# A change to a kernel

A Trainium2 kernel in raw Bass. Each change is traced through the code before it is run; then its result is given, and at the end why.

## The inputs

The reference program's inputs, by name, type and shape:

~~~text
x: float32 [4, 256, 256]
ctx_2048: float32 [4, 256, 256]
L0_ffn_gate_w: float32 [64, 256]
L0_ffn_e_bias: float32 [64]
L0_ffn_gate_proj: float32 [64, 176, 256]
L0_ffn_up_proj: float32 [64, 176, 256]
L0_ffn_down_proj: float32 [64, 256, 176]
L0_ffn_shared_gate_w: float32 [352, 256]
L0_ffn_shared_up_w: float32 [352, 256]
L0_ffn_shared_down_w: float32 [256, 352]
~~~

## The kernel

This version passes the check below. Parts that the changes do not touch are left out, as marked.

~~~python
import concourse.bass as bass
from concourse import mybir
from contextlib import ExitStack
def xattn_moe_kernel(
    nc: bass.Bass,
    x: bass.AP,
    ctx_kn: bass.AP,
    gate_kn: bass.AP,
    e_bias: bass.AP,
    w_gu: bass.AP,
    w_down: bass.AP,
    ws_gu: bass.AP,
    ws_down: bass.AP,
    xfw: bass.AP,
    planes: bass.AP,
    out: bass.AP,
):
    fp32, fp32r, bf16, fp16, i32 = mybir.dt.float32, mybir.dt.float32r, mybir.dt.bfloat16, mybir.dt.float16, mybir.dt.int32
    ALU = mybir.AluOpType
    ACT = mybir.ActivationFunctionType
    X = mybir.AxisListType.X
    P = 128
    T, H = x.shape
    BATCH = ctx_kn.shape[0]
    E = gate_kn.shape[1]
    I = w_down.shape[1]
    GU = 2 * I
    C = T // P
    CPB = C // BATCH
    HC = C // 2
    KB = H // P
    TOPK, NGROUP, TOPG = 8, 8, 4
    GSZ = E // NGROUP
    ROW = H + 2 * E
    LN_EPS, FP8_MAX, ACT_EPS, W_EPS, SCALE = 1e-5, 448.0, 1e-4, 1e-6, 2.5
    I0 = I // 2
    IS = ws_down.shape[0]
    SW = [min(P, IS - a) for a in range(0, IS, P)]
    NS = len(SW)
    TH = T // 2
    assert E & (E - 1) == 0
    assert I0 <= P and I % 2 == 0
    MAX_SLOTS = (T * TOPK + E * (P - 1)) // P
    R = 4
    LAST = 4
    EARLY = 4
    CL = C // LAST
    BLOCK = 8
    QUADS = -(-MAX_SLOTS // R)
    AHEAD = R + 2
    COLS = max(R * QUADS + AHEAD, R * (QUADS + 1) + 3)
    HALF = 127.0 / 256.0
    ROUND = 1.5 * 2.0 ** 23
    NOWHERE = 2.0 ** 20
    ctx = ExitStack()
    with ctx:
        def sb(name, shape, dt=fp32):
            return ctx.enter_context(nc.sbuf_tensor(name, shape, dt))
        def sem(name):
            return ctx.enter_context(nc.semaphore(name))
# ... lines 61 to 109 left out
        HALF_C = BATCH * KB * H // 2
# ... lines 111 to 132 left out
        cnt = sb("cnt", [E, 1])
        ntl = sb("ntl", [E, 1])
        ntl_bf = sb("ntl_bf", [E, P], bf16)
        nh_bf = sb("nh_bf", [E, 2], bf16)
        has = sb("has", [E, 1])
        base = sb("base", [P, E])
        cum_col = sb("cum_col", [E, 2])
        pos = sb("pos", [P, C, E])
        pos8 = sb("pos8", [P, C, 8])
        posj = sb("posj", [P, C, 8])
        posp = sb("posp", [P, C, 8])
        posj_h = sb("posj_h", [P, C, 8], fp16)
        posp_h = sb("posp_h", [P, C, 8], fp16)
        iota_k = sb("iota_k", [P, COLS, TOPK], fp16)
        oh_p = xc[:, 0:C * P * TOPK // 2].bitcast(fp16).rearrange("p (c q k) -> p c q k", c=C, k=TOPK)
        oh_s = early[:, 0:C * 8 * COLS // 2].bitcast(fp16).rearrange("p (c j k) -> p c j k", c=C, k=TOPK)
        oh_j_f = sb("oh_j_f", [P, C * COLS * TOPK // 2])
        oh_j = oh_j_f[:, :].bitcast(fp16).rearrange("p (c j k) -> p c j k", c=C, k=TOPK)
        slot_ge = sb("slot_ge", [E, COLS])
        used_ge = sb("used_ge", [E, E + 1])
        padv = sb("padv", [P, COLS])
        idx_tab = sb("idx_tab", [P, COLS], i32)
        slot_tab = sb("slot_tab", [1, 2], i32)
        nth_tab = sb("nth_tab", [1, COLS], i32)
        quad_tab = sb("quad_tab", [1, QUADS + 1, 2, R], i32)
        used_tab = sb("used_tab", [1, E + 1], i32)
        first_tab = sb("first_tab", [1, E + 1], i32)
        sizes = sb("sizes", [1, 2], i32)
        quads_f = sb("quads_f", [1, 2])
        last_used = sb("last_used", [1, 1])
        s_silu = early[:, 3 * C * H - 2 * TH:3 * C * H].rearrange("p (b t) -> p b t", b=2)
        s_up = early_q[:, :].rearrange("p (b t) -> p b t", b=2)
        s_int = sb("s_int", [P, 2 * NS, TH])
        gu_ring = early_c[:, 0:R * KB * GU].rearrange("p (r n) -> p r n", r=R)
        d_ring = sb("d_ring", [I0, R, 2, H])
        rows = sb("rows", [P, R, ROW])
        wcol = sb("wcol", [P, 2 * R])
        gidx = sb("gidx", [P, R], i32)
        sidx = sb("sidx", [P, 2 * R], i32)
        r_hi = sb("r_hi", [P, 2, KB, P], fp32r)
        r_lo = sb("r_lo", [P, 2, KB, P], fp32r)
        gu_hi = sb("gu_hi", [P, 2, KB * GU], fp32r)
        gu_lo = sb("gu_lo", [P, 2, KB * GU], fp32r)
        silu = early_t[:, 0:2 * I].rearrange("p (b i) -> p b i", b=2)
        inter = early_t[:, 2 * I:4 * I].rearrange("p (b i) -> p b i", b=2)
        iT = early_c[0:I0, R * KB * GU:R * KB * GU + 4 * P].rearrange("p (b s t) -> p b s t", b=2, s=2)
        y = early_cq[:, :].rearrange("p (r h) -> p r h", r=R)
        PLANE = C * H
        homes = [(early, 3), (xc, 2), (oh_j_f, 2), (early_c, 1)]
        back = [home[:, n * PLANE:(n + 1) * PLANE].rearrange("p (c h) -> p c h", c=C) for home, count in homes for n in range(count)]
        bank = [ctx.enter_context(nc.psum_tensor(f"bank{b}", [P, 512], fp32)) for b in range(8)]
        XT, GB, IT, OB = bank[0:2], bank[2:4], bank[4:6], bank[6:8]
        ld_x = [sem(f"ld_x{h}") for h in range(2)]
        ld_c, ld_gate, ld_bias, ld_sh = (sem(n) for n in ("ld_c", "ld_gate", "ld_bias", "ld_sh"))
        cqs_ok, dqq_ok, qs_ok, qv_ok = (sem(n) for n in ("cqs_ok", "dqq_ok", "qs_ok", "qv_ok"))
        made = sem("made")
        dve = sem("dve")
        ln_var, ln_std = sem("ln_var"), sem("ln_std")
        camax_ok, camaxT_ok, cmx_v, cmx_ok, cbc_ok = (sem(n) for n in ("camax_ok", "camaxT_ok", "cmx_v", "cmx_ok", "cbc_ok"))
        cv_ok, cm_ok, cq_ok, t_ok, tx_ok = (sem(n) for n in ("cv_ok", "cm_ok", "cq_ok", "t_ok", "tx_ok"))
        xq_ok, xqT_ps, xqT_ok, att_ps, att_used = (sem(n) for n in ("xq_ok", "xqT_ps", "xqT_ok", "att_ps", "att_used"))
        xf_ok, xfT_ps, xfT_ok, logit_ps, score_ok = (sem(n) for n in ("xf_ok", "xfT_ps", "xfT_ok", "logit_ps", "score_ok"))
        mask_ok, cnt_ps, ntl_ok, cum_ps = (sem(n) for n in ("mask_ok", "cnt_ps", "ntl_ok", "cum_ps"))
        ohs_ok, ohj_ok, ohp_ok = (sem(n) for n in ("ohs_ok", "ohj_ok", "ohp_ok"))
        tab_ps, ge_ok, slot_ps, regs_ok, tabs_ok = (sem(n) for n in ("tab_ps", "ge_ok", "slot_ps", "regs_ok", "tabs_ok"))
        rows_st, cw_ok, zero_ok = sem("rows_st"), sem("cw_ok"), sem("zero_ok")
        tail_ps = sem("tail_ps")
        sh_gu, sh_act, sh_up, sh_int = (sem(n) for n in ("sh_gu", "sh_act", "sh_up", "sh_int"))
        row_in = [sem(f"row_in{r}") for r in range(R)]
        gu_in = [sem(f"gu_in{r}") for r in range(R)]
        d_in = [sem(f"d_in{r}") for r in range(R)]
        y_st = [sem(f"y_st{r}") for r in range(R)]
        maskT_ps, maskT_ok, rank_ps, rank_free = (sem(n) for n in ("maskT_ps", "maskT_ok", "rank_ps", "rank_free"))
        pool_go = sem("pool_go")
        gu_there, down_there = sem("gu_there"), sem("down_there")
        wcol_ok = sem("wcol_ok")
        gidx_ok = sem("gidx_ok")
        rhi_ok, ghi_ok, glo_ok = sem("rhi_ok"), sem("ghi_ok"), sem("glo_ok")
        rT_ps, rT_ok, gu_ps, silu_ok, inter_ok, iT_ps, iT_ok, out_ps, y_ok = (
            sem(n) for n in ("rT_ps", "rT_ok", "gu_ps", "silu_ok", "inter_ok", "iT_ps", "iT_ok", "out_ps", "y_ok"))
        back_in = [sem(f"back_in{k}") for k in range(TOPK - 1)]
        final_in = [sem(f"final_in{a}") for a in range(LAST)]
        top_ok, top_ps, max_ok, max_ps, ranks_ok = (sem(n) for n in ("top_ok", "top_ps", "max_ok", "max_ps", "ranks_ok"))
        y_sum, done = sem("y_sum"), sem("done")
        block = ctx.enter_context(nc.Block())
        def chunks(dram, cols=None):
            return dram[0:T, 0:(cols or dram.shape[1])].rearrange("(c p) h -> p c h", p=P)
        ATT_BUFFER = [0, 1, 2, 0, 1, 0, 1, 0]
        ATT_BANKS = [(4, 6), (5, 7), (0, 1)]
        ATT_AFTER = {c: max(d for d in range(c) if ATT_BUFFER[d] == ATT_BUFFER[c])
                     for c in range(C) if ATT_BUFFER[c] in ATT_BUFFER[:c]}
        MADE = 17
        def loop_over_quads(eng, quads, quad):
            with eng.Fori(0, QUADS, BLOCK) as first:
                with eng.If(first < quads):
                    with eng.Fori(first, first + BLOCK, 2) as pair:
                        for n in range(2):
                            i = (pair + n).with_bounds(min_val=0, max_val=QUADS - 1)
                            with eng.If(i < quads):
                                quad(i, n)
        def load_gu(eng, e, r):
            eng.dma_start(gu_ring[:, r, :], w_gu[bass.ds(e, 1), :, :].rearrange("a p n -> (a p) n")).then_inc(gu_in[r], 16)
        def load_down(eng, e, r):
            eng.dma_start(d_ring[:, r, :, :], w_down[bass.ds(e, 1), :, :].rearrange("a (s p) h -> p (a s) h", p=I0)).then_inc(d_in[r], 16)
        def quads_of(eng):
            return eng.value_load(sizes[0:1, 0:1], min_val=1, max_val=QUADS)
        SLOT_ROWS = [(0, COLS), (COLS, COLS), (2 * COLS, E + 1), (2 * COLS + E + 1, E + 1)]
        def gather(pool, r):
            pool.wait_ge(rows_st, 32)
            pool.sem_inc(pool_go, 1)
            pool.indirect_dma_start(
                out=rows[:, r, :], out_offset=None, in_=xfw,
                in_offset=bass.IndirectOffsetOnAxis(ap=gidx[:, r:r + 1], axis=0),
                bounds_check=T - 1, oob_is_err=False).then_inc(row_in[r], 16)
        def rows_high(act, b):
            act.activation(r_hi[:, b, :, :], XT[b][:, 0:H].rearrange("p (k t) -> p k t", k=KB), ACT.Copy).then_inc(rhi_ok, 1)
        def number(eng, register):
            return eng.snap(register, min_val=0, max_val=E - 1)
        def four_registers(eng, name):
            return [eng.alloc_register(f"{name}{r}") for r in range(R)]
        def load_quad(eng, registers, quad, numbers_only=False):
            part = quad_tab[0:1, bass.ds(quad, 1), (1 if numbers_only else 0):2, :]
            eng.load(registers, part.rearrange("p q a r -> p (q a r)"))
        def weights_high(act, nth, b):
            act.activation(gu_hi[:, b:b + 1, :], gu_ring[:, bass.ds(nth % R, 1), :], ACT.Copy).then_inc(ghi_ok, 1)
        def weights_low(v, nth, b, count):
            v.wait_ge(ghi_ok, count)
            v.tensor_tensor(gu_lo[:, b:b + 1, :], gu_ring[:, bass.ds(nth % R, 1), :], gu_hi[:, b:b + 1, :].bitcast(fp32),
                            ALU.subtract).then_inc(glo_ok, 1)
        def rows_low(v, b, count):
            v.wait_ge(rhi_ok, count)
            v.tensor_tensor(r_lo[:, b, :, :], XT[b][:, 0:H].rearrange("p (k t) -> p k t", k=KB), r_hi[:, b, :, :].bitcast(fp32),
                            ALU.subtract).then_inc(rT_ok, 1)
        def copy_weight(v, e, r, place, slot):
            v.tensor_tensor(sidx[:, place:place + 1], rows[:, r, bass.ds(e + (H + E), 1)], padv[:, slot], ALU.add)
            v.tensor_copy(wcol[:, place:place + 1], rows[:, r, bass.ds(e + H, 1)]).then_inc(wcol_ok, 1)
        def combine(v, r, count):
            v.wait_ge(silu_ok, count)
            b = r % 2
            v.tensor_tensor(inter[:, b, :], silu[:, b, :], GB[b][:, I:GU], ALU.mult).then_inc(inter_ok, 1)
        def shared_gate(act, u):
            act.wait_ge(sh_gu, u + 1)
            if u >= 2:
                act.wait_ge(sh_int, u - 1)
            w = SW[u % NS]
            act.activation(s_silu[0:w, u % 2, :], bank[2 + 2 * (u % 2)][0:w, :], ACT.Silu).then_inc(sh_act, 1)
            act.activation(s_up[0:w, u % 2, :], bank[3 + 2 * (u % 2)][0:w, :], ACT.Copy).then_inc(sh_up, 1)
        @block.sync
        def _(sp):
            for h in range(2):
                sp.dma_start(x_sb[:, h * HC:(h + 1) * HC, :],
                             x[h * HC * P:(h + 1) * HC * P, :].rearrange("(c p) n -> p c n", p=P)).then_inc(ld_x[h], 16)
            sp.dma_start(c_sb[:, :, :], ctx_kn.rearrange("b (k p) n -> p (b k) n", p=P)).then_inc(ld_c, 16)
            sp.dma_start(gate_sb[:, :, :], gate_kn.rearrange("(k p) e -> p k e", p=P)).then_inc(ld_gate, 16)
            sp.dma_start(bias_sb[:, :], e_bias.partition_broadcast(P)).then_inc(ld_bias, 16)
            sp.dma_start(sgu_sb[:, :, :], ws_gu).then_inc(ld_sh, 16)
            full = IS // P * P
            sp.dma_start(sd_sb[:, 0:IS // P, :], ws_down[0:full, :].rearrange("(s p) h -> p s h", p=P)).then_inc(ld_sh, 16)
            sp.dma_start(sd_sb[0:IS - full, IS // P, :], ws_down[full:IS, :]).then_inc(ld_sh, 16)
            sp.wait_ge(xf_ok, C)
            sp.dma_start(chunks(xfw, H), xf[:, :, :]).then_inc(rows_st, 16)
            sp.wait_ge(cw_ok, 2)
            sp.dma_start(xfw[0:T, H:ROW].rearrange("(c p) h -> p c h", p=P), cwd[:, :, :, :].rearrange("p c a e -> p c (a e)")).then_inc(rows_st, 16)
            sp.wait_ge(regs_ok, 1)
            def used_expert(n):
                return sp.value_load(used_tab[0:1, bass.ds(n, 1)], min_val=0, max_val=E - 1)
            def first_slot(n):
                return sp.value_load(first_tab[0:1, bass.ds(n, 1)], min_val=1, max_val=MAX_SLOTS)
            def announce(loaded, place, loads, there):
                sp.wait_ge(loaded[place], loads * 16)
                sp.sem_inc(there, 1)
            experts = [used_expert(r) for r in range(3)]
            for r in range(3):
                load_gu(sp, experts[r], r)
            announce(gu_in, 0, 1, gu_there)
            experts.append(used_expert(3))
            load_down(sp, experts[0], 0)
            announce(gu_in, 1, 1, gu_there)
            load_gu(sp, experts[3], 3)
            load_down(sp, experts[1], 1)
            announce(gu_in, 2, 1, gu_there)
            announce(d_in, 0, 1, down_there)
            load_down(sp, experts[2], 2)
            announce(gu_in, 3, 1, gu_there)
            announce(d_in, 1, 1, down_there)
            load_down(sp, experts[3], 3)
            announce(d_in, 2, 1, down_there)
            e, first = used_expert(R), first_slot(1)
            rings = sp.value_load(sizes[0:1, 1:2], min_val=0, max_val=E // R - 1)
            quads = quads_of(sp)
            sp.wait_ge(glo_ok, first)
            load_gu(sp, e, 0)
            with sp.Fori(0, E // R - 1) as i:
                with sp.If(i < rings):
                    e, first = used_expert(i * R + R), first_slot(i * R + 1)
                    for r in range(R):
                        e_next, first_next = used_expert(i * R + (R + r + 1)), first_slot(i * R + (r + 2))
                        sp.wait_ge(glo_ok, first_next)
                        load_gu(sp, e_next, (r + 1) % R)
                        announce(gu_in, r, i + 2, gu_there)
                        sp.wait_ge(out_ps, first)
                        load_down(sp, e, r)
                        announce(d_in, (r - 1) % R, i + (1 if r == 0 else 2), down_there)
                        e, first = e_next, first_next
            announce(gu_in, 0, rings + 2, gu_there)
            announce(d_in, R - 1, rings + 1, down_there)
            def plane(k, c0, c1):
                return planes[k * T + c0 * P:k * T + c1 * P, :].rearrange("(c p) h -> p c h", p=P)
            sp.wait_ge(ranks_ok, 1)
            sp.wait_ge(sh_int, 2 * NS)
            for k in range(TOPK - 1):
                stored = sp.value_load(rank_tab[0:1, TOPK - 1 - k:TOPK - k], min_val=32, max_val=16 * QUADS + 16)
                for r in range(R):
                    sp.wait_ge(y_st[r], stored)
                if k == EARLY:
                    sp.wait_ge(y_st[1], quads * 16 + 16)
                sp.dma_start(back[k], plane(k, 0, C)).then_inc(back_in[k], 16)
            for r in range(R):
                sp.wait_ge(y_st[r], quads * 16 + 16)
            sp.wait_ge(glo_ok, quads * R + 3)
            for a in range(LAST):
                sp.dma_start(back[TOPK - 1][:, a * CL:(a + 1) * CL, :], plane(TOPK - 1, a * CL, (a + 1) * CL)).then_inc(final_in[a], 16)
            for a in range(LAST):
                sp.wait_ge(y_sum, a + 1)
                sp.dma_start(chunks(out)[:, a * CL:(a + 1) * CL, :], back[TOPK - 1][:, a * CL:(a + 1) * CL, :]).then_inc(done, 16)
            sp.wait_ge(done, 16 * LAST)
        @block.gpsimd
        def _(pool):
            steps = [0]
            def step(ins):
                steps[0] += 1
                ins.then_inc(made, 1)
            def cut(t, pattern, mult, op, fill):
                pool.affine_select(out=t, in_=t, compare_op=op, fill=fill, base=0, pattern=pattern,
                                   channel_multiplier=mult).then_inc(made, 1)
                steps[0] += 1
            step(pool.memset(ident[:, :], 0.0))
            step(pool.memset(ident_bf[:, :], 0.0))
            step(pool.memset(tri_bf[:, :], 1.0))
            step(pool.memset(trie_bf[:, :, :], 1.0))
            step(pool.memset(tie[:, :, :], 1.0))
            step(pool.memset(ones_bf[:, :], 1.0))
            step(pool.memset(ones_f[:, :], 1.0))
            step(pool.memset(rows[:, :, :], 0.0))
            pool.wait_ge(made, steps[0])
            cut(ident[:, :], [[-1, P]], 1, ALU.not_equal, 1.0)
            cut(ident_bf[:, :], [[-1, P]], 1, ALU.not_equal, 1.0)
            cut(tri_bf[:, :], [[1, P]], -1, ALU.is_gt, 0.0)
            cut(trie_bf[:, :, :], [[-1, 2], [1, E]], -1, ALU.is_ge, 0.0)
            cut(tie[:, :, :], [[1, NGROUP], [-1, NGROUP]], 0, ALU.is_gt, 0.0)
            step(pool.iota(iota_row[:, :], pattern=[[1, COLS]], base=0, channel_multiplier=0,
                           allow_small_or_imprecise_dtypes=True))
            step(pool.iota(iota_k[:, :, :], pattern=[[1, COLS], [0, TOPK]], base=0, channel_multiplier=0,
                           allow_small_or_imprecise_dtypes=True))
            step(pool.iota(token1[:, :], pattern=[[P, C]], base=1, channel_multiplier=1,
                           allow_small_or_imprecise_dtypes=True))
            step(pool.iota(token0[:, :], pattern=[[P, C]], base=0, channel_multiplier=1,
                           allow_small_or_imprecise_dtypes=True))
            assert steps[0] == MADE
# ... lines 392 to 397 left out
            def shared_product(u):
                pool.wait_ge(sh_act, u + 1)
                pool.wait_ge(sh_up, u + 1)
                w = SW[u % NS]
                pool.tensor_tensor(s_int[0:w, u, :], s_silu[0:w, u % 2, :], s_up[0:w, u % 2, :], ALU.mult).then_inc(sh_int, 1)
# ... lines 403 to 410 left out
            for u in range(NS + 1, 2 * NS):
                shared_product(u)
            quads = quads_of(pool)
            def quad(i, odd):
                for r in range(R):
                    pool.wait_ge(wcol_ok, i * R + (r + 3))
                    pool.wait_ge(gidx_ok, i * R + (r + AHEAD + 1))
                    gather(pool, (r + 2) % R)
                    pool.wait_ge(y_ok, i * R + (r + 1))
                    pool.sem_inc(pool_go, 1)
                    place = odd * R + r
                    pool.indirect_dma_start(
                        out=planes, out_offset=bass.IndirectOffsetOnAxis(ap=sidx[:, place:place + 1], axis=0),
                        in_=y[:, r, :], in_offset=None, bounds_check=TOPK * T - 1, oob_is_err=False).then_inc(y_st[r], 16)
            loop_over_quads(pool, quads, quad)
            for r in range(R):
                pool.wait_ge(row_in[r], quads * 16 + (32 if r < 2 else 16))
        @block.scalar
        def _(act):
# ... lines 430 to 433 left out
            for s in range(C * KB):
                a, n = s // KB, s % KB
                act.activation(cv[:, s * P:(s + 1) * P], c_sb[:, a, n * P:(n + 1) * P], ACT.Copy,
                               scale=cqs[:, s:s + 1]).then_inc(cv_ok, 1)
            act.wait_ge(qs_ok, 2)
            for s in range(C, C * KB):
                c, k = s // KB, s % KB
                act.activation(qv[:, s * P:(s + 1) * P], ln[:, c, k * P:(k + 1) * P], ACT.Copy,
                               scale=qs[:, s:s + 1]).then_inc(qv_ok, 1)
            def second_root(h):
                act.wait_ge(ln_var, 2 + h)
                act.activation(std[:, h * HC:(h + 1) * HC], var_e[:, h * HC:(h + 1) * HC], ACT.Sqrt).then_inc(ln_std, 1)
            for h in range(2):
                act.wait_ge(xqT_ps, h + 1)
                act.activation(xqT[:, h * HC:(h + 1) * HC, :, :], bank[2 + h][:, :].bitcast(bf16).rearrange(
                    "p (c k t) -> p c k t", c=HC, k=KB), ACT.Copy).then_inc(xqT_ok, 1)
                act.wait_ge(dqq_ok, CPB)
                for c in range(h * HC, (h + 1) * HC):
# ... lines 452 to 455 left out
                    for n in range(KB):
                        act.activation(att[:, b, n * P:(n + 1) * P], bank[ATT_BANKS[b][0]][:, n * P:(n + 1) * P], ACT.Copy,
                                       scale=dqq[:, c, 0, n:n + 1]).then_inc(t_ok, 1)
                    if c == HC + 1:
                        second_root(0)
            for h in range(2):
                for b in range(h * HC // 2, (h + 1) * HC // 2):
                    act.wait_ge(xfT_ps, b + 1)
                    act.activation(xfT[:, :, 2 * b * P:(2 * b + 2) * P].rearrange("p k (c t) -> p c k t", t=P),
                                   bank[b % 2][:, :].rearrange("p (c k t) -> p c k t", c=2, k=KB), ACT.Copy).then_inc(xfT_ok, 1)
                if h == 0:
                    second_root(1)
# ... lines 468 to 472 left out
            for h in range(2):
                act.wait_ge(maskT_ps, h + 1)
                act.activation(maskT[:, h * TH:(h + 1) * TH], bank[0][0:E, 0:TH], ACT.Copy).then_inc(maskT_ok, 1)
            for c in range(C):
                act.wait_ge(ohs_ok, c + 1)
                act.activation(oh_j[:, c, :, :], oh_s[:, c, :, :], ACT.Copy,
                               scale=token1[:, c:c + 1]).then_inc(ohj_ok, 1)
            act.wait_ge(regs_ok, 1)
            quads = quads_of(act)
            nths, first_nths = four_registers(act, "act_nth"), four_registers(act, "act_first_nth")
            load_quad(act, nths, 0, numbers_only=True)
            act.load(first_nths, nth_tab[0:1, 0:R])
            for f in range(2):
                nth = number(act, first_nths[f])
                act.wait_ge(gu_there, (nth & (E - 1)) + 1)
                weights_high(act, nth, f)
            shared_gate(act, NS + 1)
            for f in range(2):
                act.wait_ge(rT_ps, f + 1)
                rows_high(act, f)
            shared_gate(act, 2 * NS - 1)
            act.wait_ge(gu_ps, 1)
            act.activation(silu[:, 0, :], GB[0][:, 0:I], ACT.Silu).then_inc(silu_ok, 1)
            nth = number(act, first_nths[2])
            act.wait_ge(gu_there, (nth & (E - 1)) + 1)
            weights_high(act, nth, 0)
            def quad(i, odd):
                for r in range(R):
                    act.wait_ge(iT_ps, i * R + (r + 1))
                    act.activation(iT[:, r % 2, :, :], IT[r % 2][0:I0, 0:2 * P].rearrange("p (s t) -> p s t", s=2),
                                   ACT.Copy).then_inc(iT_ok, 1)
                    act.wait_ge(rT_ps, i * R + (r + 3))
                    rows_high(act, r % 2)
                    nth = number(act, nths[r])
                    if r == R - 1:
                        load_quad(act, nths, i + 1, numbers_only=True)
                    act.wait_ge(gu_there, (nth & (E - 1)) + 1)
                    act.wait_ge(gu_ps, i * R + (r + 2))
                    act.activation(silu[:, (r + 1) % 2, :], GB[(r + 1) % 2][:, 0:I], ACT.Silu).then_inc(silu_ok, 1)
                    weights_high(act, nth, (r + 1) % 2)
                    act.wait_ge(y_st[r], i * 16 + 16)
                    act.wait_ge(out_ps, i * R + (r + 1))
                    place = odd * R + r
                    act.activation(y[:, r, :], OB[r % 2][:, 0:H], ACT.Copy, scale=wcol[:, place:place + 1]).then_inc(y_ok, 1)
            loop_over_quads(act, quads, quad)
        @block.vector
        def _(v):
            made_by = [0]
            def step(ins):
                made_by[0] += 1
                ins.then_inc(dve, 1)
            def settle():
                v.wait_ge(dve, made_by[0])
            def norm_stats(src, c0, c1):
                for c in range(c0, c1):
                    step(v.bn_stats(stats[:, c, :], src[:, c, :]))
                settle()
                for c in range(c0, c1):
                    step(v.bn_aggr(mv[:, c, :], stats[:, c, :]))
                settle()
                v.tensor_scalar(var_e[:, c0:c1], mv[:, c0:c1, 1], LN_EPS, None, ALU.add).then_inc(ln_var, 1)
            def norm_rstd(c0, c1, n):
                cs = slice(c0, c1)
                v.wait_ge(ln_var, n)
                v.wait_ge(ln_std, n)
                step(v.reciprocal(rstd[:, cs], std[:, cs]))
                settle()
                step(v.tensor_tensor(nt[:, cs], rstd[:, cs], rstd[:, cs], ALU.mult))
                settle()
                step(v.scalar_tensor_tensor(nt[:, cs], nt[:, cs], -0.5, var_e[:, cs], ALU.mult, ALU.mult))
                settle()
                step(v.scalar_tensor_tensor(rstd[:, cs], nt[:, cs], 1.5, rstd[:, cs], ALU.add, ALU.mult))
                settle()
            def normalise(dst, src, c):
                return v.tensor_scalar(dst[:, c, :], src[:, c, :], mv[:, c, 0:1], rstd[:, c:c + 1],
                                       ALU.subtract, ALU.mult)
            def magnitude(to, of):
                step(v.tensor_scalar(to.bitcast(i32), of.bitcast(i32), 0x7F800000, None, ALU.bitwise_and))
                settle()
                return v.tensor_scalar(to, to, 2.0 ** -6, 1.5 * 2.0 ** 20, ALU.max, ALU.mult)
            def scales(src, floor, mul, div, to):
                step(v.tensor_scalar(div[:, :], src, floor, None, ALU.max))
                settle()
                step(v.reciprocal(mul[:, :], div[:, :]))
                settle()
                v.tensor_scalar(mul[:, :], mul[:, :], FP8_MAX, None, ALU.mult).then_inc(to, 1)
                v.tensor_scalar(div[:, :], div[:, :], 1.0 / FP8_MAX, None, ALU.mult).then_inc(to, 1)
# ... lines 560 to 596 left out
            for h in range(2):
# ... lines 598 to 607 left out
                v.tensor_tensor(xq[:, h * HC:(h + 1) * HC, :].rearrange("p c n -> p (c n)"), qv[:, es], qm[:, es],
                                ALU.subtract).then_inc(xq_ok, 1)
            v.wait_ge(cm_ok, 1)
            for h in range(2):
                es = slice(h * HALF_C, (h + 1) * HALF_C)
                step(v.tensor_tensor(cv[:, es], cv[:, es], cm[:, es], ALU.add))
                settle()
                v.tensor_tensor(cq_flat[:, es], cv[:, es], cm[:, es], ALU.subtract).then_inc(cq_ok, 1)
            v.wait_ge(dqq_ok, CPB)
            def attend(c):
                v.wait_ge(att_ps, 2 * c + 2)
                v.wait_ge(tx_ok, c + 1)
                for n in range(KB):
                    cols = slice(n * P, (n + 1) * P)
                    ins = v.scalar_tensor_tensor(x1[:, c, cols], bank[ATT_BANKS[ATT_BUFFER[c]][1]][:, cols], dqq[:, c, 1, n:n + 1],
                                                 att[:, ATT_BUFFER[c], cols], ALU.mult, ALU.add)
                    if n == KB - 1:
                        ins.then_inc(att_used, 1)
                    else:
                        step(ins)
# ... lines 628 to 684 left out
            settle()
            step(v.tensor_scalar(ntl[:, :], cnt[:, :], ROUND, ROUND, ALU.add, ALU.subtract))
            settle()
            step(v.tensor_scalar(has[:, :], ntl[:, :], 1.0, None, ALU.min))
# ... lines 689 to 719 left out
            settle()
            step(v.tensor_scalar(posj[:, :, :], posj[:, :, :], ROUND, ROUND, ALU.add, ALU.subtract))
            settle()
            step(v.tensor_copy(posj_h[:, :, :], posj[:, :, :]))
# ... lines 724 to 727 left out
            def register_tables():
# ... lines 729 to 738 left out
                step(v.tensor_scalar(quad_tab[:, :, 1, :], quad_of(nth_ps, 3), last_used[:, 0:1], None, ALU.min))
                step(v.tensor_scalar(nth_tab[:, :], nth_ps, last_used[:, 0:1], None, ALU.min))
                settle()
                v.tensor_scalar(sizes[:, :], quads_f[:, :], ROUND, ROUND, ALU.add, ALU.subtract).then_inc(regs_ok, 1)
                v.wait_ge(regs_ok, 1)
            for c in range(C):
# ... lines 745 to 752 left out
                v.tensor_tensor(oh_p[:, c, :, :], posp_h[:, c, :].unsqueeze(1).to_broadcast([P, P, TOPK]),
                                iota_k[:, 0:P, :], ALU.is_equal).then_inc(ohp_ok, 1)
            quads = quads_of(v)
            experts, nths = four_registers(v, "v_expert"), four_registers(v, "v_nth")
            first_experts, first_nths = four_registers(v, "v_first_expert")[:2], four_registers(v, "v_first_nth")
            load_quad(v, experts + nths, 0)
            v.load(first_experts, slot_tab[0:1, :])
            v.load(first_nths, nth_tab[0:1, 0:R])
            v.wait_ge(tab_ps, 1)
            step(v.tensor_scalar(padv[:, :], bank[6][:, 0:COLS], 0.0, NOWHERE, ALU.is_equal, ALU.mult))
# ... lines 763 to 767 left out
            for f in range(2):
                weights_low(v, number(v, first_nths[f]), f, f + 1)
            for f in range(2):
                v.wait_ge(rT_ps, f + 1)
                rows_low(v, f, f + 1)
                copy_weight(v, number(v, first_experts[f]), f, f, slice(f, f + 1))
                v.tensor_copy(gidx[:, f:f + 1], idx_tab[:, R + f:R + f + 1]).then_inc(gidx_ok, 1)
            v.wait_ge(top_ps, 1)
# ... lines 776 to 778 left out
            combine(v, 0, 1)
            weights_low(v, number(v, first_nths[2]), 0, 3)
            settle()
            step(v.tensor_scalar(rank_quads[:, :], rank_quads[:, :], ROUND, ROUND, ALU.add, ALU.subtract))
            settle()
            v.tensor_scalar(rank_tab[:, :], rank_quads[:, :], 16.0, 32.0, ALU.mult, ALU.add).then_inc(ranks_ok, 1)
            def quad(i, odd):
                for r in range(R):
                    g = (r + 2) % R
                    v.wait_ge(rT_ps, i * R + (r + 3))
                    rows_low(v, r % 2, i * R + (r + 3))
                    copy_weight(v, number(v, experts[r]), g, (odd * R + r + 2) % (2 * R), bass.ds(i * R + (r + 2), 1))
                    combine(v, (r + 1) % R, i * R + (r + 2))
                    v.tensor_copy(gidx[:, g:g + 1], idx_tab[:, bass.ds(i * R + (r + AHEAD), 1)]).then_inc(gidx_ok, 1)
                    nth = number(v, nths[r])
                    if r == R - 1:
                        load_quad(v, experts + nths, i + 1)
                    weights_low(v, nth, (r + 1) % 2, i * R + (r + 4))
            loop_over_quads(v, quads, quad)
            v.wait_ge(back_in[1], 16)
            for k in range(2, TOPK - 1):
# ... lines 800 to 813 left out
        def _(pe):
# ... lines 815 to 834 left out
            def turn_normalised(h):
                for c in range(h * HC, (h + 1) * HC):
                    pe.wait_ge(xf_ok, c + 1)
                    for k in range(KB):
                        at = ((c % 2) * KB + k) * P
                        ins = pe.transpose(bank[(c // 2) % 2][:, at:at + P], xf[:, c, k * P:(k + 1) * P], ident[:, :])
                    if c % 2:
                        ins.then_inc(xfT_ps, 1)
            def logits(h):
                pe.wait_ge(ld_gate, 16)
                for c in range(h * HC, (h + 1) * HC):
                    pe.wait_ge(xfT_ok, c // 2 + 1)
                    at = (c - h * HC) * E
                    for k in range(KB):
                        ins = pe.matmul(bank[4 + h][:, at:at + E], xfT[:, k, c * P:(c + 1) * P], gate_sb[:, k, :],
                                        start=(k == 0), stop=(k == KB - 1))
                ins.then_inc(logit_ps, 1)
# ... lines 852 to 864 left out
            def last_sums(a):
                cs = slice(a * CL, (a + 1) * CL)
                pe.matmul(bank[LAST + a][:, :], ident[:, :], x1[:, cs, :].rearrange("p c h -> p (c h)"), start=True, stop=False)
                for n in range(CL):
                    c = a * CL + n
                    h, at = c // HC, (c % HC) * P
                    for s in range(NS):
                        pe.matmul(bank[LAST + a][:, n * H:(n + 1) * H], s_int[0:SW[s], h * NS + s, at:at + P], sd_sb[0:SW[s], s, :],
                                  start=False, stop=False)
                pe.matmul(bank[LAST + a][:, :], ident[:, :], back[0][:, cs, :].rearrange("p c h -> p (c h)"),
                          start=False, stop=True).then_inc(tail_ps, 1)
            def counts():
                pe.wait_ge(mask_ok, 2)
                for c in range(C):
                    for d in range(c + 1):
                        pe.matmul(bank[0][:, c * E:(c + 1) * E], (tri_bf if d == c else ones_bf)[:, :], mask_bf[:, d, :],
                                  start=(d == 0), stop=(d == c))
                for c in range(C):
                    ins = pe.matmul(bank[1][0:E, 0:1], mask_bf[:, c, :], ones_bf[:, 0:1], start=(c == 0), stop=(c == C - 1))
                ins.then_inc(cnt_ps, 1)
            def cumulate():
                pe.wait_ge(ntl_ok, 2)
                pe.matmul(bank[1][:, 0:2 * E], ntl_bf[:, :], trie_bf[:, :, :].rearrange("p a e -> p (a e)"), start=True, stop=True)
                pe.matmul(bank[1][0:E, 2 * E:2 * E + 2], trie_bf[:, 0, :], nh_bf[:, :], start=True, stop=True).then_inc(cum_ps, 1)
            def slot_experts():
                pe.wait_ge(ge_ok, 2)
                rows_of = ((ones_f[0:E, 0:1], slot_ge), (has[:, 0:1], slot_ge), (ones_f[0:E, 0:1], used_ge), (ntl[:, 0:1], used_ge))
                for (a, n), (weight, beyond) in zip(SLOT_ROWS, rows_of):
                    ins = pe.matmul(bank[1][0:1, a:a + n], weight, beyond[:, :], start=True, stop=True)
                ins.then_inc(slot_ps, 1)
# ... lines 895 to 897 left out
                        pe.wait_ge(rank_free, 1)
                    else:
                        pe.wait_ge(maskT_ok, 1)
                    for c in range(HC):
                        ins = pe.matmul(bank[0][0:E, c * P:(c + 1) * P], mask_bf[:, h * HC + c, :], ident_bf[:, :], start=True, stop=True)
                    ins.then_inc(maskT_ps, 1)
                pe.wait_ge(maskT_ok, 2)
                for c in range(C):
                    ins = pe.matmul(bank[0][:, c * E:(c + 1) * E], maskT[:, c * P:(c + 1) * P], trie_bf[:, 1, :], start=True, stop=True)
                ins.then_inc(rank_ps, 1)
            def places(c):
                pe.wait_ge(ohj_ok, c + 1)
                pe.wait_ge(ohp_ok, c + 1)
                for k in range(TOPK):
                    ins = pe.matmul(bank[6][:, 0:COLS], oh_p[:, c, :, k], oh_j[:, c, :, k],
                                    start=(c == 0 and k == 0), stop=(c == C - 1 and k == TOPK - 1))
                if c == C - 1:
                    ins.then_inc(tab_ps, 1)
            turn_normalised(0)
            logits(0)
            pe.wait_ge(ld_sh, 48)
            shared_gate_up(0)
            turn_normalised(1)
            logits(1)
            for u in range(1, NS):
                shared_gate_up(u)
            counts()
            cumulate()
            shared_gate_up(NS)
            slot_experts()
            ranks()
            for c in range(C):
                places(c)
            for u in range(NS + 1, 2 * NS):
                shared_gate_up(u)
            def turn_rows(r, b):
                for k in range(KB):
                    ins = pe.transpose(XT[b][:, k * P:(k + 1) * P], rows[:, r, k * P:(k + 1) * P], ident[:, :])
                ins.then_inc(rT_ps, 1)
            def gate_up(b):
                parts = [(gu, r, k) for k in range(KB) for gu, r in ((gu_hi, r_hi), (gu_lo, r_hi), (gu_hi, r_lo))]
                for s, (gu, r, k) in enumerate(parts):
                    ins = pe.matmul(GB[b][:, 0:GU], r[:, b, k, :], gu[:, b, k * GU:(k + 1) * GU],
                                    start=(s == 0), stop=(s == len(parts) - 1))
                ins.then_inc(gu_ps, 1)
            pe.wait_ge(top_ok, 1)
            pe.transpose(bank[7][0:TOPK, H:H + P], slot_top[:, :], ident[:, :]).then_inc(top_ps, 1)
            pe.wait_ge(tabs_ok, 1)
            for f in range(2):
                pe.wait_ge(row_in[f], 16)
                turn_rows(f, f)
            pe.wait_ge(sh_up, NS + 2)
            pe.wait_ge(glo_ok, 1)
            pe.wait_ge(rT_ok, 1)
            gate_up(0)
            pe.wait_ge(max_ok, 1)
            pe.matmul(bank[7][0:1, H + P:H + P + TOPK], slot_max[:, :], ident[0:TOPK, 0:TOPK], start=True, stop=True).then_inc(max_ps, 1)
            pe.wait_ge(sh_act, 2 * NS)
            pe.wait_ge(sh_up, 2 * NS)
            nths = four_registers(pe, "pe_nth")
            pe.load(nths, nth_tab[0:1, 0:R])
            quads = quads_of(pe)
            def quad(i, odd):
                for r in range(R):
                    b = r % 2
                    pe.wait_ge(row_in[(r + 2) % R], i * 16 + (16 if r + 2 < R else 32))
                    turn_rows((r + 2) % R, b)
                    pe.wait_ge(inter_ok, i * R + (r + 1))
                    for s in range(2):
                        ins = pe.transpose(IT[b][0:I0, s * P:(s + 1) * P], inter[:, b, s * I0:(s + 1) * I0], ident[:, :])
                    ins.then_inc(iT_ps, 1)
                    pe.wait_ge(glo_ok, i * R + (r + 2))
                    pe.wait_ge(rT_ok, i * R + (r + 2))
                    gate_up((r + 1) % 2)
                    nth = number(pe, nths[r])
                    place = bass.ds(nth % R, 1)
                    pe.wait_ge(down_there, (nth & (E - 1)) + 1)
                    if r == R - 1:
                        pe.load(nths, nth_tab[0:1, bass.ds(i * R + R, R)])
                    pe.wait_ge(iT_ok, i * R + (r + 1))
                    for s in range(2):
                        ins = pe.matmul(OB[b][:, 0:H], iT[:, b, s, :], d_ring[:, place, s, :], start=(s == 0), stop=(s == 1))
                    ins.then_inc(out_ps, 1)
            loop_over_quads(pe, quads, quad)
            pe.wait_ge(sh_int, 2 * NS)
            pe.wait_ge(back_in[0], 16)
            for a in range(LAST):
                if a == 2:
                    pe.wait_ge(y_ok, quads * R)
                last_sums(a)
def kernel(x, ctx_2048, L0_ffn_gate_w, L0_ffn_e_bias, L0_ffn_gate_proj, L0_ffn_up_proj, L0_ffn_down_proj,
           L0_ffn_shared_gate_w, L0_ffn_shared_up_w, L0_ffn_shared_down_w):
    import numpy as np
    import concourse.bacc as bacc
    from concourse.bass_utils import run_bass_kernel_spmd
    def arr(a):
        return np.asarray(a)
    def by_half(w):
        return w.reshape(w.shape[0], w.shape[1] // 128, 128).transpose(2, 1, 0)
    def gate_up(gate, up):
        return by_half(np.concatenate([gate, up])).reshape(128, -1)
    xs = arr(x)
    b, s, h = xs.shape
    t = b * s
    gate_w = arr(L0_ffn_gate_w)
    e = gate_w.shape[0]
    down = arr(L0_ffn_down_proj)
    i = down.shape[2]
    host = {
        "x": xs.reshape(t, h),
        "ctx_kn": arr(ctx_2048).transpose(0, 2, 1),
        "gate_kn": gate_w.T,
        "e_bias": arr(L0_ffn_e_bias),
        "w_gu": np.stack([gate_up(g, u) for g, u in zip(arr(L0_ffn_gate_proj), arr(L0_ffn_up_proj))]),
        "w_down": down.transpose(0, 2, 1),
        "ws_gu": by_half(np.concatenate([arr(L0_ffn_shared_gate_w), arr(L0_ffn_shared_up_w)])),
        "ws_down": arr(L0_ffn_shared_down_w).T,
    }
# ... lines 1016 to 1018 left out
    ins = [nc.dram_tensor(k, v.shape, mybir.dt.from_np(v.dtype), kind="ExternalInput").ap() for k, v in host.items()]
    xfw = nc.dram_tensor("xfw", (t, h + 2 * e), fp32).ap()
    planes = nc.dram_tensor("planes", (8 * t + 512, h), fp32).ap()
    out = nc.dram_tensor("out", (t, h), fp32, kind="ExternalOutput").ap()
# ... lines 1023 to 1026 left out
~~~

## The check

Each version is built for the chip and then run in the instruction-level simulator with its race detector on. The run must end, and the outputs must be finite and agree with the reference within bounds. A version can fail by a data race, a semaphore race, a deadlock, NaN or inf, wrong values, a read of memory that it has not written, or a refusal by the build. The simulator fills memory that was never written with NaN and refuses most reads of bytes that still belong to an earlier tile. The race detector takes semaphore waits and drains, with what follows from them, as order. Queue order serves between TensorE's matmuls and transposes, except in the row-tile case below; on another engine it does not order a compute instruction's write after an earlier compute instruction's read, whatever the distance. It also counts as data races, when nothing orders them, two engines on one PSUM bank and 32-partition quadrant, reads included; two matmuls from different row tiles of one tiling mode into one bank and quadrant; and two Pool instructions in which different Q7 cores both read or both write the same 16 partitions, the cores being counted from each operand's start partition. A wait on an engine's compute instruction covers its earlier compute instructions. Most reads of SBUF or PSUM bytes last written under another tensor's name are refused, padding included.

## Change 1, to the kernel above

~~~diff
--- before.py
+++ after.py
@@ -169,10 +169,11 @@
         wcol = sb("wcol", [P, 2 * R])
         gidx = sb("gidx", [P, R], i32)
         sidx = sb("sidx", [P, 2 * R], i32)
-        r_hi = sb("r_hi", [P, 2, KB, P], fp32r)
-        r_lo = sb("r_lo", [P, 2, KB, P], fp32r)
-        gu_hi = sb("gu_hi", [P, 2, KB * GU], fp32r)
-        gu_lo = sb("gu_lo", [P, 2, KB * GU], fp32r)
+        r_hi = sb("r_hi", [P, 2, P], fp32r)
+        r_lo = sb("r_lo", [P, 2, P], fp32r)
+        r_all = sb("r_all", [P, 2, P])
+        gu_hi = sb("gu_hi", [P, 2, GU], fp32r)
+        gu_lo = sb("gu_lo", [P, 2, GU], fp32r)
         silu = early_t[:, 0:2 * I].rearrange("p (b i) -> p b i", b=2)
         inter = early_t[:, 2 * I:4 * I].rearrange("p (b i) -> p b i", b=2)
         iT = early_c[0:I0, R * KB * GU:R * KB * GU + 4 * P].rearrange("p (b s t) -> p b s t", b=2, s=2)
@@ -245,7 +246,7 @@
                 in_offset=bass.IndirectOffsetOnAxis(ap=gidx[:, r:r + 1], axis=0),
                 bounds_check=T - 1, oob_is_err=False).then_inc(row_in[r], 16)
         def rows_high(act, b):
-            act.activation(r_hi[:, b, :, :], XT[b][:, 0:H].rearrange("p (k t) -> p k t", k=KB), ACT.Copy).then_inc(rhi_ok, 1)
+            act.activation(r_hi[:, b, :], XT[b][:, 0:P], ACT.Copy).then_inc(rhi_ok, 1)
         def number(eng, register):
             return eng.snap(register, min_val=0, max_val=E - 1)
         def four_registers(eng, name):
@@ -254,15 +255,15 @@
             part = quad_tab[0:1, bass.ds(quad, 1), (1 if numbers_only else 0):2, :]
             eng.load(registers, part.rearrange("p q a r -> p (q a r)"))
         def weights_high(act, nth, b):
-            act.activation(gu_hi[:, b:b + 1, :], gu_ring[:, bass.ds(nth % R, 1), :], ACT.Copy).then_inc(ghi_ok, 1)
+            act.activation(gu_hi[:, b:b + 1, :], gu_ring[:, bass.ds(nth % R, 1), 0:GU], ACT.Copy).then_inc(ghi_ok, 1)
         def weights_low(v, nth, b, count):
             v.wait_ge(ghi_ok, count)
-            v.tensor_tensor(gu_lo[:, b:b + 1, :], gu_ring[:, bass.ds(nth % R, 1), :], gu_hi[:, b:b + 1, :].bitcast(fp32),
+            v.tensor_tensor(gu_lo[:, b:b + 1, :], gu_ring[:, bass.ds(nth % R, 1), 0:GU], gu_hi[:, b:b + 1, :].bitcast(fp32),
                             ALU.subtract).then_inc(glo_ok, 1)
         def rows_low(v, b, count):
             v.wait_ge(rhi_ok, count)
-            v.tensor_tensor(r_lo[:, b, :, :], XT[b][:, 0:H].rearrange("p (k t) -> p k t", k=KB), r_hi[:, b, :, :].bitcast(fp32),
-                            ALU.subtract).then_inc(rT_ok, 1)
+            v.tensor_tensor(r_lo[:, b, :], XT[b][:, 0:P], r_hi[:, b, :].bitcast(fp32), ALU.subtract).then_inc(rT_ok, 1)
+            v.tensor_copy(r_all[:, b, :], XT[b][:, P:H]).then_inc(rT_ok, 1)
         def copy_weight(v, e, r, place, slot):
             v.tensor_tensor(sidx[:, place:place + 1], rows[:, r, bass.ds(e + (H + E), 1)], padv[:, slot], ALU.add)
             v.tensor_copy(wcol[:, place:place + 1], rows[:, r, bass.ds(e + H, 1)]).then_inc(wcol_ok, 1)
@@ -320,14 +321,14 @@
             e, first = used_expert(R), first_slot(1)
             rings = sp.value_load(sizes[0:1, 1:2], min_val=0, max_val=E // R - 1)
             quads = quads_of(sp)
-            sp.wait_ge(glo_ok, first)
+            sp.wait_ge(gu_ps, first)
             load_gu(sp, e, 0)
             with sp.Fori(0, E // R - 1) as i:
                 with sp.If(i < rings):
                     e, first = used_expert(i * R + R), first_slot(i * R + 1)
                     for r in range(R):
                         e_next, first_next = used_expert(i * R + (R + r + 1)), first_slot(i * R + (r + 2))
-                        sp.wait_ge(glo_ok, first_next)
+                        sp.wait_ge(gu_ps, first_next)
                         load_gu(sp, e_next, (r + 1) % R)
                         announce(gu_in, r, i + 2, gu_there)
                         sp.wait_ge(out_ps, first)
@@ -934,11 +935,15 @@
                 for k in range(KB):
                     ins = pe.transpose(XT[b][:, k * P:(k + 1) * P], rows[:, r, k * P:(k + 1) * P], ident[:, :])
                 ins.then_inc(rT_ps, 1)
-            def gate_up(b):
-                parts = [(gu, r, k) for k in range(KB) for gu, r in ((gu_hi, r_hi), (gu_lo, r_hi), (gu_hi, r_lo))]
-                for s, (gu, r, k) in enumerate(parts):
-                    ins = pe.matmul(GB[b][:, 0:GU], r[:, b, k, :], gu[:, b, k * GU:(k + 1) * GU],
-                                    start=(s == 0), stop=(s == len(parts) - 1))
+            def gate_up(b, nth, count):
+                place = bass.ds(nth % R, 1)
+                pe.wait_ge(gu_there, (nth & (E - 1)) + 1)
+                pe.wait_ge(glo_ok, count)
+                pe.wait_ge(rT_ok, 2 * count)
+                parts = ((gu_hi[:, b, :], r_hi), (gu_lo[:, b, :], r_hi), (gu_hi[:, b, :], r_lo),
+                         (gu_ring[:, place, GU:KB * GU], r_all))
+                for s, (gu, r) in enumerate(parts):
+                    ins = pe.matmul(GB[b][:, 0:GU], r[:, b, :], gu, start=(s == 0), stop=(s == len(parts) - 1))
                 ins.then_inc(gu_ps, 1)
             pe.wait_ge(top_ok, 1)
             pe.transpose(bank[7][0:TOPK, H:H + P], slot_top[:, :], ident[:, :]).then_inc(top_ps, 1)
@@ -947,15 +952,15 @@
                 pe.wait_ge(row_in[f], 16)
                 turn_rows(f, f)
             pe.wait_ge(sh_up, NS + 2)
-            pe.wait_ge(glo_ok, 1)
-            pe.wait_ge(rT_ok, 1)
-            gate_up(0)
+            downs, gus, first_nths = (four_registers(pe, n) for n in ("pe_down", "pe_gu", "pe_first_nth"))
+            pe.load(first_nths, nth_tab[0:1, 0:R])
+            pe.load(downs, nth_tab[0:1, 0:R])
+            pe.load(gus, nth_tab[0:1, 1:R + 1])
+            gate_up(0, number(pe, first_nths[0]), 1)
             pe.wait_ge(max_ok, 1)
             pe.matmul(bank[7][0:1, H + P:H + P + TOPK], slot_max[:, :], ident[0:TOPK, 0:TOPK], start=True, stop=True).then_inc(max_ps, 1)
             pe.wait_ge(sh_act, 2 * NS)
             pe.wait_ge(sh_up, 2 * NS)
-            nths = four_registers(pe, "pe_nth")
-            pe.load(nths, nth_tab[0:1, 0:R])
             quads = quads_of(pe)
             def quad(i, odd):
                 for r in range(R):
@@ -966,14 +971,13 @@
                     for s in range(2):
                         ins = pe.transpose(IT[b][0:I0, s * P:(s + 1) * P], inter[:, b, s * I0:(s + 1) * I0], ident[:, :])
                     ins.then_inc(iT_ps, 1)
-                    pe.wait_ge(glo_ok, i * R + (r + 2))
-                    pe.wait_ge(rT_ok, i * R + (r + 2))
-                    gate_up((r + 1) % 2)
-                    nth = number(pe, nths[r])
+                    gate_up((r + 1) % 2, number(pe, gus[r]), i * R + (r + 2))
+                    nth = number(pe, downs[r])
                     place = bass.ds(nth % R, 1)
                     pe.wait_ge(down_there, (nth & (E - 1)) + 1)
                     if r == R - 1:
-                        pe.load(nths, nth_tab[0:1, bass.ds(i * R + R, R)])
+                        pe.load(downs, nth_tab[0:1, bass.ds(i * R + R, R)])
+                        pe.load(gus, nth_tab[0:1, bass.ds(i * R + (R + 1), R)])
                     pe.wait_ge(iT_ok, i * R + (r + 1))
                     for s in range(2):
                         ins = pe.matmul(OB[b][:, 0:H], iT[:, b, s, :], d_ring[:, place, s, :], start=(s == 0), stop=(s == 1))
~~~

### Trace

1. Hunks in order.
   - Allocations: `r_hi` and `r_lo` shrink to [P, 2, P], `gu_hi` and `gu_lo` to [P, 2, GU]. `r_all` [P, 2, P] in fp32 is new.
   - `rows_high`: reads only `XT[b][:, 0:P]`.
   - `weights_high`, `weights_low`: read columns 0:GU of the ring place.
   - `rows_low`: half-size subtract, then a new `tensor_copy` of `XT[b][:, P:H]`. Each adds 1 to `rT_ok`.
   - SP: the two waits on `glo_ok` before `load_gu` become waits on `gu_ps`.
   - `gate_up`: takes `nth` and `count`, waits on `gu_there`, `glo_ok` and `rT_ok`, then issues three fp32r matmuls and one fp32 matmul from `gu_ring` and `r_all`.
   - PE prologue and quad: register sets `downs`, `gus`, `first_nths` replace `nths`, and the loads move earlier.

2. Shapes. `last_sums` writes CL*H columns over a whole bank through a [P, 512] output. `bank[7][..., H + P:H + P + TOPK]` must fit in 512, so H is at most 376 and a multiple of 128. The xfT copy (c=2, k=KB, t=128 filling 512) gives KB = 2 and H = 256, and with `last_sums` CL = 2, C = 8, T = 1024. `XT[b][:, P:H]` is then 128 columns, which matches `r_all[:, b, :]`. `bank[0][:, c * E:(c + 1) * E]` with C = 8 allows E up to 64.

3. Arithmetic. Is the k = 1 half paired correctly? `by_half` lays a partition out as k, then 2I, so `GU:KB * GU` is k = 1. `turn_rows` puts k = 1 of the rows at `XT[b][:, P:2P]`. The product r_all.T @ ring half is the missing half of the sum. The k = 0 half keeps hi*hi, lo*hi and hi*lo. The start flag is on s = 0 and stop on s = 3, in one bank, and the group is not interrupted in bank 2 + b. The terms agree with the old sum.

4. Operand legality. `gu_ring` and `r_all` are both fp32, so the fourth matmul has one dtype on both sides. The moving operand [P, 1, GU] with a register offset has the form of `d_ring[:, place, s, :]` in the down product. Output is GU fp32 columns of one bank, as before. The DVE copy has one PSUM input and an SBUF output, which the Trainium skill allows for VectorE. All start at partition 0.

5. `rT_ok` counts. Row set c (1-based) leaves the counter at 2c once its copy is done. `gate_up(0, ..., 1)` waits for 2; in quad i = 0, r = 0 the wait is 4; for r = 3 it is 10; at i = 5, r = 1 the count is 23 and the wait 46. Row set 23 uses buffer 0, and `(r + 1) % 2` is 0. Both increments come from one engine in order, so no other increment can meet the wait. With the largest slot count near 127, the last value is about 2 * 130.

6. Can PE overwrite XT[b] while DVE still copies it? Quad r turns row set i*4+r+3 into XT[r%2], whose last tenant is set i*4+r+1. The preceding `gate_up` had count i*4+r+1 and waited for `rT_ok` 2*(i*4+r+1), which includes the new copy. For i = 0, r = 0 the prologue wait of 2 covers set 1. ACT reads the bank only before `rhi_ok`, and next time only after `rT_ps`, so ACT and DVE never read it together. The bank rule is closed by `pe.wait_ge(rT_ok, 2 * count)`.

7. Can DVE overwrite `r_all[b]` while a matmul reads it? The DVE write of set i*4+r+3 follows `v.wait_ge(rT_ps, i * R + (r + 3))`. PE issued that transpose after gate_up count i*4+r+1, the last reader of buffer r%2. The Trainium skill's PSUM page states that matmuls start and complete in program order, so the semaphore covers it. `r_hi` and `r_lo` have the same cover.

8. `gu_hi` and `gu_lo`. ACT writes buffer (r+1)%2 after `gu_ps` i*4+r+2, the count that read that buffer. The prologue's third write follows `act.wait_ge(gu_ps, 1)`. DVE follows through `ghi_ok`.

9. Ring place chosen by PE. gate_up of slot i*4+r+1 needs that slot's number. `gus` starts as nth_tab 1..4, so r = 0 gives slot 1 and r = 3 gives slot 4. At r = 3 it reloads from i*4+5, which is 4(i+1)+1. `downs` reloads from 4(i+1). Both reloads come after the snapped numbers have been used. The last reload ends at 4*(QUADS-1)+9 = 4*QUADS+5, below COLS of at least 4*QUADS+7. PE now allocates 12 registers; DVE already allocates 16.

10. Is `nth_tab` ready at the earlier load? The old load came after `glo_ok`. The new one follows `pe.wait_ge(sh_up, NS + 2)`. ACT raises that value in `shared_gate(act, NS + 1)`, which it reaches only after `act.wait_ge(regs_ok, 1)`. The printed tail of `register_tables` writes `nth_tab`, settles, then raises `regs_ok`. That chain closes it.

11. Does DMA data reach PE in order? SP waits for the load's 16 per turn, then `sem_inc(there, 1)`; `gate_up` waits `gu_there` for its own expert. Reuse of a place: expert 4 goes to place 0 after `gu_ps >= first_slot(1)`, so every slot of expert 0 has been multiplied. Expert 5 goes to place 1 after first_slot(2). Since gate_up itself waited for `glo_ok` count, which followed `ghi_ok`, the ACT and DVE reads of those slots are also done.

12. Can the later release deadlock? For slot t of expert j, announcing gu for j needs `gu_ps >= first(j-2)`, at most t-2 as each expert has a slot. ACT at iteration s asks for slot s+3, so at most s+1 is needed. Having passed `iT_ps` s+1, PE has already issued gate_up of slots 0..s, giving s+1. Example: s = 1, slot 4, expert 4 needs `gu_ps` 2, and slots 0 and 1 are issued. The earlier `out_ps` demand is first(j-4), at most s-1, also met.

13. Down side. Down for slot s of expert j sits behind announce gu j+1, which needs `gu_ps >= first(j-1)`, at most s-1, and `out_ps >= first(j-2)`, at most s-2. PE has given s+2 and s. At the tail `gu_ps` ends at quads*4+1, whereas `glo_ok` ends at quads*4+3. Is a wait above quads*4+1 possible? A first slot is a count of used slots, which the quads must cover; most of `register_tables` is left out, so the padding values are not visible. Real experts never need more than the slots before them.

14. The end. `back[7]` lies in `early_c` over the ring. SP waits `y_st[r]` for quads*16+16; the last y store follows `y_ok`, then `out_ps` quads*4, which PE issues after gate_up count quads*4+1. The last ring read by PE is covered, and `glo_ok` quads*4+3 still covers DVE.

15. Weighing. No fault was met. The riskiest new access is the PE read of `gu_ring[:, place, GU:KB * GU]` against the DMA refill, closed by `sp.wait_ge(gu_ps, first_next)` and, at the end, by the `y_st` waits. What remains is small: hidden first-slot padding and fp32 beside fp32r in one group. The forecast is a pass.

Verdict before the run: it passes the check (chance of passing: 87 in 100).

### Result

The version passed the check. It also gave the right result on a Trainium2 chip.

## Why change 1 passed

A near version failed with a data race:

~~~text
PsumBankConflict: PSUM bank conflict (core 0): Activation READ(bank0) and the earlier DVE READ(bank0) both use PSUM bank 0, partitions 0-31, and nothing orders them: the earlier instruction is DVE instruction #276 and engine Activation is only synchronized with DVE instructions through #270.
Prior Instruction I-1765 : DVE TensorCopy wait:S[rT_ps]>=1 out=[dt.float32@r_all_set:[[256, 128], [1, 128]]] in=[dt.float32@bank0_set+128:[[512, 128], [1, 128]]]  update:S[rT_ok]++1
Current Instruction I-1016 : ACT Activation wait:S[rT_ps]>=1 out=[dt.float32r@r_hi_set:[[256, 128], [1, 128]]] in=[dt.float32@bank0_set:[[512, 128], [1, 128]], 0, 1, 0] func=ActivationFunctionType.Copy  update:S[rhi_ok]++1
~~~

From that version to this one:

~~~diff
--- before.py
+++ after.py
@@ -262,7 +262,7 @@
                             ALU.subtract).then_inc(glo_ok, 1)
         def rows_low(v, b, count):
-            v.tensor_copy(r_all[:, b, :], XT[b][:, P:H]).then_inc(rT_ok, 1)
             v.wait_ge(rhi_ok, count)
             v.tensor_tensor(r_lo[:, b, :], XT[b][:, 0:P], r_hi[:, b, :].bitcast(fp32), ALU.subtract).then_inc(rT_ok, 1)
+            v.tensor_copy(r_all[:, b, :], XT[b][:, P:H]).then_inc(rT_ok, 1)
         def copy_weight(v, e, r, place, slot):
             v.tensor_tensor(sidx[:, place:place + 1], rows[:, r, bass.ds(e + (H + E), 1)], padv[:, slot], ALU.add)
@@ -351,5 +351,5 @@
             for r in range(R):
                 sp.wait_ge(y_st[r], quads * 16 + 16)
-            sp.wait_ge(gu_ps, quads * R + 1)
+            sp.wait_ge(glo_ok, quads * R + 3)
             for a in range(LAST):
                 sp.dma_start(back[TOPK - 1][:, a * CL:(a + 1) * CL, :], plane(TOPK - 1, a * CL, (a + 1) * CL)).then_inc(final_in[a], 16)
~~~

The easiest place to break was the new DVE read of the transpose bank. `rows_high` on ACT reads `XT[b][:, 0:P]`, and the added `v.tensor_copy(r_all[:, b, :], XT[b][:, P:H])` reads other columns of the same bank. Disjoint columns do not help: the check and the skill's PSUM page both count two engines on one bank and quadrant as a conflict, reads included.

`v.wait_ge(rhi_ok, count)` keeps it right, because it stands before both DVE reads. ACT has finished its read when it raises `rhi_ok`. It next reads that bank only after a later `rT_ps`, which PE raises after `gate_up` has passed `pe.wait_ge(rT_ok, 2 * count)`, and that value includes the copy.

In the near version the copy stood above the `rhi_ok` wait. The message names exactly that pair: DVE TensorCopy I-1765 and ACT Activation I-1016, both with only `S[rT_ps]>=1`, on bank 0, partitions 0-31.

The other differing line, `sp.wait_ge(glo_ok, quads * R + 3)`, orders the last DVE reads of `gu_ring` before the `back[TOPK - 1]` load. The message does not concern it, and the older `gu_ps` wait with the copy moved is not run.

The trace in hindsight. Step 6 decided it: "ACT reads the bank only before `rhi_ok`", although it names the PE wait as the closing line and leaves DVE's `v.wait_ge(rhi_ok, count)` unquoted. Step 9 has one false phrase: "Both reloads come after the snapped numbers have been used". At r = 3 the down matmul still uses `place` after `pe.load(downs, ...)`; it is safe because `number` returns a `snap`. The other recounts hold: wait 46 at count 23, 12 PE registers against 16 on DVE, `gu_ps` ending at quads*4+1 and `glo_ok` at quads*4+3. Step 13 rested on the left-out part of `register_tables`; the result settles the padding doubt for the tested input, and also step 15's doubt on fp32 beside fp32r in one group.

To carry over. When a change gives an engine a read of a PSUM bank and 32-partition quadrant that another engine also reads, check that semaphore waits (direct or through a third engine) or drains, with what follows from them, order each read of the one against those of the other, even where the columns are disjoint.
